# A change to a kernel

A Trainium2 kernel in raw Bass for eight cores. Each change is traced through the code before it is run; then its result is given, and at the end why.

## The inputs

From the reference program:

~~~python
kernel_name = 'mk_recurrent_d1_jaxref_2048_e7dc9e'
def setup_inputs(seed: int = 0):
    np.random.seed(seed)
    _w = jnp.asarray
    def _L0_attn_setup():
        import jax, jax.numpy as jnp
        import numpy as np
        import math
        DIM = 2048
        NUM_HEADS = 32
        HEAD_DIM = DIM // NUM_HEADS
        SEQ_LEN = 2048
        BATCH = 2
        ROPE_BASE = 10000.0
        def apply_rope(inputs, positions):
            head_dim = inputs.shape[-1]
            fraction = 2.0 * jnp.arange(head_dim // 2, dtype=inputs.dtype) / head_dim
            timescale = ROPE_BASE ** fraction
            sinusoid = positions[:, None] / timescale[None, None, :]
            sinusoid = sinusoid[..., None]
            sin = jnp.sin(sinusoid)
            cos = jnp.cos(sinusoid)
            first, second = jnp.split(inputs, 2, axis=-1)
            return jnp.concatenate([first * cos - second * sin, second * cos + first * sin], axis=-1)
        key = jax.random.key(seed)
        ks = jax.random.split(key, 9)
        s = 0.02
        inp = {'x': jax.random.normal(ks[0], (BATCH, SEQ_LEN, DIM), dtype=jnp.float32), 'wq_w': jax.random.normal(ks[1], (DIM, DIM), dtype=jnp.float32) * s, 'wq_b': jnp.zeros((DIM,), dtype=jnp.float32), 'wk_w': jax.random.normal(ks[2], (DIM, DIM), dtype=jnp.float32) * s, 'wk_b': jnp.zeros((DIM,), dtype=jnp.float32), 'wv_w': jax.random.normal(ks[3], (DIM, DIM), dtype=jnp.float32) * s, 'wv_b': jnp.zeros((DIM,), dtype=jnp.float32), 'wo_w': jax.random.normal(ks[4], (DIM, DIM), dtype=jnp.float32) * s, 'wo_b': jnp.zeros((DIM,), dtype=jnp.float32)}
        return inp
    _L0_attn_in = _L0_attn_setup()
    def _L0_ffn_setup():
        import jax, jax.numpy as jnp
        import numpy as np
        EPS = 1e-08
        def _quantize(w):
            gamma = jnp.mean(jnp.abs(w))
            return jnp.clip(jnp.round(w / (gamma + EPS)), -1.0, 1.0)
        def _bitlinear(x, w):
            return jnp.matmul(x, _quantize(w).T)
        key = jax.random.key(seed)
        k1, k2, k3, k4 = jax.random.split(key, 4)
        d, h = (2048, 5632)
        x = jax.random.normal(k1, (4, 2048, d), dtype=jnp.float32)
        w1 = jax.random.normal(k2, (h, d), dtype=jnp.float32)
        w2 = jax.random.normal(k3, (h, d), dtype=jnp.float32)
        w3 = jax.random.normal(k4, (d, h), dtype=jnp.float32)
        return {'x': x, 'w1': w1, 'w2': w2, 'w3': w3}
    _L0_ffn_in = _L0_ffn_setup()
    _d = {
        "L0_attn_x": _L0_attn_in["x"],
        "L0_attn_wq_w": _L0_attn_in["wq_w"],
        "L0_attn_wq_b": _L0_attn_in["wq_b"],
        "L0_attn_wk_w": _L0_attn_in["wk_w"],
        "L0_attn_wk_b": _L0_attn_in["wk_b"],
        "L0_attn_wv_w": _L0_attn_in["wv_w"],
        "L0_attn_wv_b": _L0_attn_in["wv_b"],
        "L0_attn_wo_w": _L0_attn_in["wo_w"],
        "L0_attn_wo_b": _L0_attn_in["wo_b"],
        "L0_ffn_w1": _L0_ffn_in["w1"],
        "L0_ffn_w2": _L0_ffn_in["w2"],
        "L0_ffn_w3": _L0_ffn_in["w3"],
    }
    _x0 = _d["L0_attn_x"]
    _d["L0_attn_x"] = jax.random.normal(jax.random.fold_in(jax.random.key(seed), 1), (8, 2048, 2048), dtype=_x0.dtype)
    del _x0
    return _d
~~~

## The kernel

This version passes the check below. Parts that the changes do not touch are left out, as marked.

~~~python
import contextlib
import numpy as np
import ml_dtypes
import concourse.bass as bass
import concourse.mybir as mybir
from concourse.bass_utils import run_bass_kernel_spmd
F32 = mybir.dt.float32
BF16 = mybir.dt.bfloat16
FP8 = mybir.dt.float8e4
AF = mybir.ActivationFunctionType
ALU = mybir.AluOpType
AX = mybir.AxisListType
L, D, H, NH = 2048, 2048, 5632, 32
LT, DT, HT, NP = L // 128, D // 128, H // 128, NH // 2
SPP = 20
NS = NP * SPP
NG = 2 * HT * 2
STEP = [(qb, kt0, kt0 == 0, kt0 + 2 == 4 * qb + 4) for qb in range(4) for kt0 in range(0, 4 * qb + 4, 2)]
BLOCK_END = {}
for _p in range(NP):
    for _i, _s in enumerate(STEP):
        if _s[3]:
# ... lines 23 to 65 stand in the diff
for _r, (_kind, _p, _a) in enumerate(RING):
    if _kind in "qk" and len(_kind) == 1:
        PIECE[_kind, _p, _a] = len(PIECE)
ROTS = {s: [] for s in range(NS + 4)}
for _s in range(NS):
    for _r in ENDS[_s]:
        if RING[_r][0] in ("q", "k"):
            ROTS[_s + 2].append(RING[_r])
GAM = {}
for _s in range(NS):
    if (_s // SPP) % 4 and _s % SPP not in (9, 13, 16, 17) and len(GAM) < NG:
        GAM[_s] = len(GAM)
assert len(GAM) == NG
# ... lines 79 to 98 left out
def build_nc():
    nc = bass.Bass("TRN2", target_bir_lowering=False, detect_race_conditions=False)
    def ext(name, sh, dt=F32):
        return nc.dram_tensor(name, sh, dt, kind="ExternalInput")
    def internal(name, sh, dt):
        return nc.dram_tensor(name, sh, dt, kind="Internal")
# ... lines 105 to 107 left out
    wo_in = ext("wo", [NP * 128, D])
    w1_in, w2_in = ext("w1", [HT * 128, DT * 128]), ext("w2", [HT * 128, DT * 128])
    w3_in = ext("w3", [HT * 128, D])
    bqk_in = ext("bqk", [128, 2 * NP])
    bv_in, bo_in = ext("bv", [1, D]), ext("bo", [1, D])
    rope_in = ext("rope", [NP * 128, 2 * L], BF16)
    cb_in = ext("cb", [128, 320], BF16)
    cf_in = ext("cf", [128, 256])
    out_t = nc.dram_tensor("out", [L, D], F32, kind="ExternalOutput")
    ctx_d = internal("ctx_d", [NP * 128, L], BF16)
    sum_d = internal("sum_d", [2, 2048], F32)
    rec_d = internal("rec_d", [2, 1024], F32)
    s_d = internal("s_d", [L, D], BF16)
    hid_d = internal("hid_d", [8 * 128, HT * 256], BF16)
    es = contextlib.ExitStack()
    def sem(name):
        return es.enter_context(nc.semaphore(name))
    def sems(name, n):
        return [sem(f"{name}{i}") for i in range(n)]
    def sb(name, sh, dt):
        return es.enter_context(nc.sbuf_tensor(name, sh, dt))
# ... lines 129 to 135 stand in the diff
    th = sb("th", [128, 3], F32)
    nth = sb("nth", [128, 3], F32)
    nmx = sb("nmx", [128, 2], F32)
    mx = sb("mx", [1, 4], F32)
    pr = sb("pr", [1, 2], F32)
    rt = sb("rt", [1, 2], F32)
# ... lines 142 to 148 stand in the diff
    TOP = nc.sbuf_top
    BASE = TOP - 204800
    def at(name, sh, dt, off):
        return nc.alloc_sbuf_tensor_at(name, sh, dt, offset=BASE + off)
    nc.sbuf_top = BASE
    XNT = at("XNT", [128, DT * L], BF16, 0)
    VB = [at(f"VB{i}", [128, LT * 512], BF16, 65536 + i * 16384) for i in range(2)]
    WV = at("WV", [128, DT * 512], BF16, 98304)
    WQK = [at(f"WQK{i}", [128, 2 * DT * 128], BF16, 114688 + i * 8192) for i in range(2)]
    RAW = at("RAW", [128, 2 * L], BF16, 131072)
    SWP = at("SWP", [128, L], BF16, 139264)
    ROT0 = at("ROT0", [128, 2 * L], BF16, 143360)
    CTXO = [at(f"CTXO{i}", [128, 512], BF16, 151552 + i * 1024) for i in range(2)]
# ... lines 162 to 169 stand in the diff
    SQ = [at(f"SQ{i}", [128, L], BF16, 196608 + i * 4096) for i in range(2)]
    XB = [at(f"XB{i}", [128, D], F32, o) for i, o in enumerate((81920, 90112, 155648, 163840, 180224))]
    XNB = [at(f"XNB{i}", [128, D], BF16, 172032 + i * 4096) for i in range(2)]
    LNJ = at("LNJ", [128, D], BF16, 151552)
    WO_PLACE = ([98304 + i * 4096 for i in range(4)] + [65536 + i * 4096 for i in range(4)]
                + [114688 + i * 4096 for i in range(4)] + [131072, 135168, 143360, 147456])
    WO = [at(f"WO{i}", [128, D], BF16, o) for i, o in enumerate(WO_PLACE)]
    BO = at("BO", [128, D], BF16, 139264)
    CTXL = [at(f"CTXL{i}", [128, NP * 256], BF16, o) for i, o in enumerate((188416, 81920, 90112))]
    SOUT = [at(f"SOUT{i}", [128, 1024], BF16, 196608 + i * 2048) for i in range(4)]
    W3R = at("W3R", [128, HT * D], FP8, 65536)
    WST = [at(f"WST{i}", [128, 2048], F32, 155648 + i * 8192) for i in range(3)]
    T8 = [at(f"T8_{i}", [128, 2 * DT * 128], FP8, 180224 + i * 4096) for i in range(2)]
    HIDS = [at(f"HIDS{i}", [128, 512], BF16, 188416 + i * 1024) for i in range(8)]
    SIG = [at(f"SIG{i}", [128, 512], BF16, 196608 + i * 1024) for i in range(4)]
    GJ = at("GJ", [128, 2048], BF16, 200704)
    HL = [at(f"HL{i}", [128, HT * 256], BF16, o) for i, o in enumerate((155648, 0, 22528))]
    XT = [at(f"XT{i}", [128, 1024], F32, 45056 + i * 4096) for i in range(4)]
    ST = [at(f"ST{i}", [128, 1024], BF16, 61440 + i * 2048) for i in range(2)]
    OT = [at(f"OT{i}", [128, 1024], F32, 180224 + i * 4096) for i in range(2)]
    GT = [at(f"GT{i}", [128, 1024], BF16, 196608 + i * 2048) for i in range(2)]
# ... lines 191 to 193 left out
    pT = banks([(f"pT{i}", [128, 1024], BF16) for i in range(4)])
    psA, psB, R0, R1, CX, SM = banks([("psA", [128, 1024], F32), ("psB", [128, 1024], F32),
                                      ("R0", [128, 512], F32), ("R1", [128, 512], F32),
                                      ("CX", [128, 512], F32), ("SM", [128, 512], F32)])
# ... lines 198 to 209 stand in the diff
    p_x1, p_up, p_dn = sem("p_x1"), sem("p_up"), sem("p_dn")
    a_st, a_sum, a_std, a_exp, a_sig, a_g3, a_g = (sem("a_st"), sem("a_sum"), sem("a_std"), sem("a_exp"),
                                                   sem("a_sig"), sem("a_g3"), sem("a_g"))
    v_init, v_nm, v_rs, v_xn, v_xnt = sem("v_init"), sem("v_nm"), sem("v_rs"), sem("v_xn"), sem("v_xnt")
    v_ring, v_sq, v_rm, v_rot, v_pr = sem("v_ring"), sem("v_sq"), sem("v_rm"), sem("v_rot"), sem("v_pr")
    v_mask, v_zero, v_cev, v_sev, v_ra, v_rcp, v_scl = (sem("v_mask"), sem("v_zero"), sem("v_cev"),
                                                        sem("v_sev"), sem("v_ra"), sem("v_rcp"), sem("v_scl"))
    v_gam, v_gs, v_th, v_oev, v_qg, v_q = (sem("v_gam"), sem("v_gs"), sem("v_th"), sem("v_oev"), sem("v_qg"),
                                           sem("v_q"))
    v_up, v_gm, v_out = sem("v_up"), sem("v_gm"), sem("v_out")
    o_rt = sem("o_rt")
# ... lines 221 to 223 left out
    def sync_program(e):
        def load_x(t):
            e.dma_start(out=XB[t % 5][:, :], in_=x_in.ap()[t * 128:(t + 1) * 128, :]).then_inc(l_x[t % 5], 16)
        def swaps(kind, p, lb):
            n = PIECE[kind, p, lb]
            e.wait_ge(v_ring, USE[kind, p, lb] + 1)
            if n >= 4:
                e.wait_ge(v_rot, n - 3)
            c = (n % 4) * 512
            for q in range(4):
                src = (q ^ 1) * 32
                e.dma_start(out=SWP[q * 32:q * 32 + 32, c:c + 512],
                            in_=RAW[src:src + 32, rot_cols(kind, lb)]).then_inc(l_swp[n % 4], 16)
        def load_tab(p):
# ... lines 238 to 279 stand in the diff
                e.dma_start(out=ctx_d.ap()[p * 128:(p + 1) * 128, qb * 512:(qb + 1) * 512],
                            in_=CTXO[b % 2][:, :]).then_inc(s_ctx[qb], 16)
        def load_ctx(c):
            e.wait_ge(s_ctx[c // 2], 16 * NP)
            if c == 0:
                e.wait_ge(v_rot, 8 * NP)
            elif c < 3:
                e.wait_ge(p_pv, NS)
            else:
                e.wait_ge(p_o, 4 * (c - 2))
            e.dma_start(out=bass.AP(CTXL[c % 3], 0, [[NP * 256, 128], [256, NP], [1, 256]]),
                        in_=bass.AP(ctx_d, c * 256, [[L, 128], [128 * L, NP], [1, 256]])).then_inc(l_ctx[c % 3], 16)
        def load_stage(k):
# ... lines 293 to 298 left out
            src = {"w1": w1_in, "w2": w2_in, "g3": w3_in, "w3": w3_in}[what]
            e.dma_start(out=WST[k % 3][:, :], in_=src.ap()[j * 128:(j + 1) * 128, :]).then_inc(l_st[k % 3], 16)
        for t in range(5):
            load_x(t)
        for lt in range(LT):
            if lt + 5 < LT:
                e.wait_ge(v_xn, lt + 1)
                load_x(lt + 5)
            if lt in (6, 10, 14):
                swaps("q", 0, (lt - 6) // 4)
                swaps("k", 0, (lt - 6) // 4)
        swaps("q", 0, 3)
        swaps("k", 0, 3)
# ... lines 312 to 323 stand in the diff
            if s % SPP == SPP - 1 and s // SPP + 2 < NP:
                load_tab(s // SPP + 2)
            if s == NS - 1:
                load_ctx(0)
        for k in range(32):
            if k >= 1:
                block_steps(NS + k)
# ... lines 331 to 333 left out
            if k == 3:
                e.wait_ge(p_s, 2 * NS)
                load_stage(0)
                load_stage(1)
            if k == 9:
                e.wait_ge(v_scl, 4 * NP)
# ... lines 340 to 363 left out
        for n in range(33):
# ... lines 365 to 369 left out
            lt, c0, w = (n // 2, (n % 2) * 1024, 1024) if n < 31 else (15, 1024 + (n - 31) * 512, 512)
            e.wait_ge(v_out, n + 1)
            e.dma_start(out=out_t.ap()[lt * 128:(lt + 1) * 128, c0:c0 + w], in_=OT[n % 2][:, 0:w]
                        ).then_inc(s_out[n % 2], 16)
        e.wait_ge(s_out[0], 16 * 17)
# ... lines 375 to 384 stand in the diff
                e.wait_ge(a_sum, t)
            if t >= 2:
                e.wait_ge(a_st, t - 1)
            e.activation(LNJ[:, :], XB[t % 5][:, :], AF.Copy, accum_out=st[:, 6 * t:6 * t + 1]).then_inc(a_sum, 1)
        e.wait_ge(v_init, 2)
        total(0)
        for t in range(LT):
            if t + 1 < LT:
# ... lines 393 to 395 left out
            e.wait_ge(a_sum, min(t + 2, LT))
# ... lines 397 to 399 left out
            e.activation(st[:, c + 3:c + 4], st[:, c + 2:c + 3], AF.Sqrt, bias=eps[:, :], scale=1.0 / D
                         ).then_inc(a_std, 1)
        for s in range(NS):
            p = s // SPP
            qb, kt0, first, last = STEP[s % SPP]
            if s % SPP == 0:
                e.wait_ge(v_ring, USE["b2", p, 0] + 1)
            if s >= 2:
                e.wait_ge(p_pv, s - 1)
            for h in range(2):
                e.wait_ge(p_s, 2 * s + 1 + h)
                src, dst = PSC[h][:, :], PB[s % 2][:, h * 1024:(h + 1) * 1024]
                if last:
                    src = bass.AP(PSC[h], 256, [[1024, 128], [512, 2], [1, 256]])
                    dst = bass.AP(PB[s % 2], h * 1024 + 256, [[2048, 128], [512, 2], [1, 256]])
                g = 2 * (p % 2) + h
                e.activation(dst, src, AF.Exp, bias=negm[:, g:g + 1], scale=0.125).then_inc(a_exp, 1)
        for n in range(32):
            lt, nh = n // 2, n % 2
# ... lines 419 to 423 left out
        for ht in range(HT):
            g3 = [k for k in TILES_OF[ht] if STAGE[k][0] == "g3"]
            for lb in range(4):
# ... lines 427 to 432 left out
                for k in g3[lb - 1:lb] if lb else []:
# ... lines 434 to 437 left out
                    e.activation(GJ[:, :], WST[k % 3][:, :], AF.Abs, accum_out=gacc[:, NG + j:NG + j + 1]
# ... lines 439 to 443 left out
            if n >= 2:
                e.wait_ge(v_gm, n - 1)
            e.activation(GT[n % 2][:, 0:w], PP[min(n, 31) % 4][:, c0:c0 + w], AF.Silu).then_inc(a_g, 1)
# ... lines 447 to 456 stand in the diff
                    e.wait_ge(l_wv, 32 * (p + 1))
            if kind in ("q", "k"):
                w = (kind == "k") * DT * 128
                for dt in range(a, b):
                    t = e.matmul(bank[:, :], WQK[p % 2][:, w + dt * 128:w + dt * 128 + 128],
                                 XNT[:, dt * L + n * 512:dt * L + n * 512 + 512],
                                 start=(dt == 0), stop=(dt == DT - 1))
                if b == DT:
                    t.then_inc(p_ring, 1)
            elif kind == "V":
                for dt in range(a, b):
                    t = e.matmul(bank[:, :], XNT[:, dt * L + n * 128:dt * L + n * 128 + 128],
                                 WV[:, dt * 512:(dt + 1) * 512], start=(dt == 0), stop=(dt == DT - 1))
                if b == DT:
                    t.then_inc(p_ring, 1)
            elif kind in ("nq", "nk"):
                m = kind[1]
                e.wait_ge(v_sq, PIECE[m, p, 3] + 1)
                for lb in range(4):
                    t = e.matmul(bank[lb * 32:lb * 32 + 32, :], blk,
# ... lines 477 to 482 stand in the diff
                                 start=True, stop=True)
                t.then_inc(p_ring, 1)
            else:
                e.wait_ge(o_rt, p + 1)
                e.matmul(bank[:, 0:2], ones_f[0:1, :], rt[:, :], start=True, stop=True).then_inc(p_ring, 1)
        def scores(s):
            p = s // SPP
            qb, kt0, first, last = STEP[s % SPP]
            rt_ = ROT[p % 2]
            if s % SPP == 0:
                e.wait_ge(v_rot, 8 * (p + 1))
            for j in range(2):
                d = max(0, kt0 + j - 4 * qb) * 128
                c0 = 0 if qb == 0 and kt0 == 0 else d
                for h in range(2):
# ... lines 498 to 503 left out
                    if j == 1:
                        t.then_inc(p_s, 1)
        def context(s):
# ... lines 507 to 512 left out
            if first:
                if qb == 0:
                    e.wait_ge(v_zero, p + 1)
                    e.wait_ge(v_ring, USE["V", p // 4, 15] + 1)
                if s >= 1:
                    e.wait_ge(v_cev, 4 * p + qb)
                    e.wait_ge(v_sev, 4 * p + qb)
            v = VB[(p // 4) % 2]
            for j in range(2):
                c0 = max(0, kt0 + j - 4 * qb) * 128
                for h in range(2):
                    for q in range(2):
                        o = h * 64 + q * 32
                        vo = (kt0 + j) * 512 + (p % 4) * 128 + o
                        e.matmul(CX[o:o + 32, c0:512], v[:, vo:vo + 32],
                                 PB[s % 2][:, h * 1024 + j * 512 + c0:h * 1024 + (j + 1) * 512],
                                 start=(first and j == 0), stop=(last and j == 1))
            for h in range(2):
                for j in range(2):
                    c0 = 0 if qb == 0 and first else max(0, kt0 + j - 4 * qb) * 128
                    o = h * 64 + j * 32
                    t = e.matmul(SM[o:o + 32, c0:512], ones32,
# ... lines 535 to 541 stand in the diff
                if lt >= 2:
                    e.wait_ge(v_xnt, 2 * (lt - 2) + hf + 1)
                for j in range(8):
                    dt = hf * 8 + j
                    t = e.transpose(pT[2 * (lt % 2) + hf][:, j * 128:(j + 1) * 128],
# ... lines 547 to 556 stand in the diff
                ring_use(r, a, b)
            if s >= 1:
                context(s - 1)
            if s + 1 < NS:
                scores(s + 1)
        def out_item(n):
            lt, nh = n // 2, n % 2
            if n == 0:
                e.wait_ge(v_ring, NR)
                e.wait_ge(l_wo, 16 * 16)
            elif n < 3:
                e.wait_ge(a_exp, 2 * NS)
            else:
                e.wait_ge(v_oev, n - 2)
            c = lt // 2
            e.wait_ge(l_ctx[c % 3], 16 * (c // 3 + 1))
            for p in range(NP):
                for q in range(2):
                    o = nh * 1024 + q * 512
                    t = e.matmul(POS[n % 3][:, q * 512:(q + 1) * 512],
                                 CTXL[c % 3][:, p * 256 + (lt % 2) * 128:p * 256 + (lt % 2) * 128 + 128],
# ... lines 578 to 581 left out
        for n in range(1, 32):
            out_item(n)
            if n == 3:
                e.wait_ge(v_gs, 2)
                e.wait_ge(v_sev, 4 * NP)
                e.matmul(SM[:, 0:2], ones_f, gs[:, 0:2], start=True, stop=True).then_inc(p_th, 1)
        for it in range(4 * HT):
# ... lines 589 to 609 left out
        for n in range(32):
            lt, nh = n // 2, n % 2
# ... lines 612 to 634 left out
    def dve_program(e):
        e.memset(eps[:, :], 1e-5).then_inc(v_init, 1)
        e.memset(half[:, :], 0.5).then_inc(v_init, 1)
        def mean(t):
            c = 6 * t
            e.wait_ge(a_sum, t + 1)
            e.tensor_scalar(st[:, c + 1:c + 2], st[:, c:c + 1], -1.0 / D, None, ALU.mult).then_inc(v_nm, 1)
        def normalise(t):
# ... lines 643 to 646 left out
            e.tensor_tensor(st[:, c + 5:c + 6], st[:, c + 1:c + 2], st[:, c + 4:c + 5], ALU.mult).then_inc(v_rs, 1)
            e.wait_ge(v_rs, 2 * t + 2)
            if t >= 2:
                e.wait_ge(p_tr, 2 * (t - 1))
            e.tensor_scalar(XNB[t % 2][:, :], XB[t % 5][:, :], st[:, c + 4:c + 5], st[:, c + 5:c + 6],
                            ALU.mult, ALU.add).then_inc(v_xn, 1)
        def turned(t):
            for hf in range(2):
                e.wait_ge(p_tr, 2 * t + hf + 1)
                dst = bass.AP(XNT, hf * 8 * L + t * 128, [[DT * L, 128], [L, 8], [1, 128]])
                src = bass.AP(pT[2 * (t % 2) + hf], 0, [[1024, 128], [128, 8], [1, 128]])
# ... lines 658 to 668 stand in the diff
                                ).then_inc(v_ring, 1)
                e.wait_ge(v_ring, r + 1)
                e.tensor_tensor(SQ[kind == "k"][:, n * 512:(n + 1) * 512], RAW[:, rot_cols(kind, n)],
# ... lines 672 to 683 stand in the diff
                e.tensor_reduce(nmx[:, i:i + 1], bank[:, :], AX.X, ALU.max).then_inc(v_ring, 1)
            elif kind == "b1":
                e.tensor_reduce(mx[:, :], bass.AP(bank, 0, [[512, 1], [128, 2], [16, 2], [32, 4]]),
                                AX.X, ALU.max).then_inc(v_ring, 1)
                e.wait_ge(v_ring, r + 1)
                e.tensor_tensor(pr[:, :], mx[:, 0:2], mx[:, 2:4], ALU.mult).then_inc(v_pr, 1)
            else:
                if p >= 2:
                    e.wait_ge(a_exp, 2 * SPP * (p - 1))
                g = 2 * (p % 2)
                e.tensor_scalar(negm[:, g:g + 2], bank[:, 0:2], -0.125, None, ALU.mult).then_inc(v_ring, 1)
        def rotate(kind, p, lb):
            n = PIECE[kind, p, lb]
            c = (n % 4) * 512
# ... lines 698 to 704 stand in the diff
            e.tensor_tensor(SWP[:, c:c + 512], SWP[:, c:c + 512], TAB[:, L + lb * 512:L + (lb + 1) * 512],
                            ALU.mult).then_inc(v_rm, 1)
            e.wait_ge(v_rm, 2 * n + 2)
# ... lines 708 to 738 stand in the diff
            qb, kt0, first, last = STEP[s % SPP]
            d0 = (kt0 - 4 * qb) * 128
            e.wait_ge(a_exp, 2 * s + 2)
# ... lines 742 to 747 stand in the diff
        def quantise(k):
            what, j = STAGE[k]
            n = NQ_TO[k]
            mi = {"w1": 0, "w2": 1, "w3": 2}[what]
            if what == "w3":
                dst = W3R[:, j * D:(j + 1) * D]
# ... lines 754 to 761 left out
            e.scalar_tensor_tensor(dst, WST[k % 3][:, :], nth[:, mi:mi + 1], dst, ALU.is_le, ALU.subtract,
                                   saturate=False).then_inc(v_q, 1)
        def threshold(src, mi, w):
# ... lines 765 to 771 stand in the diff
                mean(t + 1)
# ... lines 773 to 793 stand in the diff
            for r in ENDS[s]:
                ring_out(r)
            if s in MASKS_TO:
                mask(s)
            for piece in ROTS[s]:
                rotate(*piece)
            if s in GAM:
                c = GAM[s]
                e.wait_ge(l_g[c % 2], 16 * (c // 2 + 1))
                e.tensor_reduce(gacc[:, c:c + 1], GST[c % 2][:, :], AX.X, ALU.add, apply_absolute_value=True
                                ).then_inc(v_gam, 1)
        e.wait_ge(l_bo, 16)
        for n in range(32):
            nh = n % 2
            block_steps(NS + n)
# ... lines 809 to 811 left out
            e.tensor_tensor(SOUT[n % 4][:, :], POS[n % 3][:, :], BO[:, nh * 1024:(nh + 1) * 1024], ALU.add
                            ).then_inc(v_oev, 1)
            if n == 2:
                e.wait_ge(v_gam, NG)
# ... lines 816 to 824 left out
        for ht in range(HT):
# ... lines 826 to 844 left out
            if ht == 21:
                e.wait_ge(a_g3, HT)
                e.tensor_reduce(gs[:, 2:3], gacc[:, NG:NG + HT], AX.X, ALU.add).then_inc(v_gs, 1)
        for n in range(33):
# ... lines 849 to 855 left out
            e.tensor_tensor(OT[n % 2][:, 0:w], GT[n % 2][:, 0:w], ST[m % 2][:, c0:c0 + w], ALU.mult
# ... lines 857 to 859 left out
            e.tensor_tensor(OT[n % 2][:, 0:w], OT[n % 2][:, 0:w], XT[m % 4][:, c0:c0 + w], ALU.add
                            ).then_inc(v_out, 1)
    def pool_program(e):
        def load_wqk(p):
            for m in range(2):
                w = m * DT * 128
# ... lines 866 to 871 stand in the diff
        def load_wo(p):
            e.dma_start(out=WO[p][:, :], in_=wo_in.ap()[p * 128:(p + 1) * 128, :]).then_inc(l_wo, 16)
        def root(p):
            e.wait_ge(v_pr, p + 1)
            if p == 0:
                e.wait_ge(v_init, 2)
# ... lines 878 to 913 stand in the diff
            e.dma_start(out=bass.AP(hid_d, 2 * lb * 128 * HT * 256 + ht * 256,
                                    [[HT * 256, 128], [128 * HT * 256, 2], [1, 256]]),
                        in_=bass.AP(HIDS[it % 8], 0, [[512, 128], [256, 2], [1, 256]])).then_inc(s_hid[it % 8], 16)
        e.wait_ge(p_up, 4 * HT + 1)
        for n in range(32):
            lt, c0 = n // 2, (n % 2) * 1024
            if n >= 4:
                e.wait_ge(v_out, n - 3)
            e.dma_start(out=XT[n % 4][:, :], in_=x_in.ap()[lt * 128:(lt + 1) * 128, c0:c0 + 1024]
# ... lines 923 to 925 left out
            e.dma_start(out=ST[n % 2][:, :], in_=s_d.ap()[lt * 128:(lt + 1) * 128, c0:c0 + 1024]
# ... lines 927 to 934 left out
def make_consts():
# ... lines 936 to 947 left out
    cb = np.zeros((128, 320), np.float32)
# ... lines 949 to 953 left out
    cf = np.concatenate([np.eye(128), np.ones((128, 128))], 1).astype(np.float32)
    return rope.reshape(NP * 128, 2 * L).astype(ml_dtypes.bfloat16), cb.astype(ml_dtypes.bfloat16), cf
def make_in_maps(x_all, wq, bq, wk, bk, wv, bv, wo, bo, w1, w2, w3, n_cores):
# ... lines 957 to 960 left out
    rope, cb, cf = make_consts()
# ... lines 962 to 985 left out
~~~

## The check

Each version is built for the chip and then run in the instruction-level simulator with its race detector on. The run must end, and the outputs must be finite and agree with the reference within bounds. A version can fail by a data race, a semaphore race, a deadlock, NaN or inf, wrong values, a read of memory that it has not written, or a refusal by the build. The simulator fills memory that was never written with NaN and refuses most reads of bytes that still belong to an earlier tile. The race detector takes semaphore waits and drains, with what follows from them, as order. Queue order serves between TensorE's matmuls and transposes, except in the row-tile case below; on another engine it does not order a compute instruction's write after an earlier compute instruction's read, whatever the distance. It also counts as data races, when nothing orders them, two engines on one PSUM bank and 32-partition quadrant, reads included; two matmuls from different row tiles of one tiling mode into one bank and quadrant; and two Pool instructions in which different Q7 cores both read or both write the same 16 partitions, the cores being counted from each operand's start partition. A wait on an engine's compute instruction covers its earlier compute instructions. Most reads of SBUF or PSUM bytes last written under another tensor's name are refused, padding included.

## Change 1, to the kernel above

~~~diff
--- before.py
+++ after.py
@@ -23,43 +23,68 @@
             BLOCK_END[_p * SPP + _i] = 4 * _p + _s[0]
 DIAG = [i for i in range(NS) if STEP[i % SPP][1] >= 4 * STEP[i % SPP][0]]
 MASKS_TO = {s: n + 1 for n, s in enumerate(DIAG)}
-RING = []
+RING, BANK, BEFORE = [], [], []
+_last, _next = [-1, -1], 0
+def _use(kind, p, a, bank):
+    RING.append((kind, p, a))
+    BANK.append(bank)
+    BEFORE.append(-1)
+    return len(RING) - 1
+def _follow(r):
+    BEFORE[r] = _last[BANK[r]]
+    _last[BANK[r]] = r
+def _item(kind, p, a, norm=None):
+    global _next
+    b, _next = _next, 1 - _next
+    if norm is None:
+        r = _use(kind, p, a, b)
+        _follow(r)
+        return [(r, 0, DT)]
+    rn = _use(norm[0], norm[1], 0, 1 - b)
+    r = _use(kind, p, a, b)
+    _follow(r)
+    _follow(rn)
+    return [(r, 0, DT // 2), (rn, 0, 1), (r, DT // 2, DT)]
 PRE = {}
-def _use(kind, p, a):
-    RING.append((kind, p, a))
-    return len(RING) - 1
 for _lt in range(LT):
     PRE[_lt] = []
     if _lt >= 1 and _lt % 4 == 0:
-        PRE[_lt] += [_use("q", 0, _lt // 4 - 1), _use("k", 0, _lt // 4 - 1)]
+        PRE[_lt] += _item("q", 0, _lt // 4 - 1) + _item("k", 0, _lt // 4 - 1)
     if 1 <= _lt <= 10:
-        PRE[_lt].append(_use("V", 0, _lt - 1))
-PRE[LT - 1] += [_use("q", 0, 3), _use("k", 0, 3), _use("V", 0, 10), _use("nq", 0, 0), _use("V", 0, 11),
-                _use("nk", 0, 0), _use("V", 0, 12), _use("b1", 0, 0), _use("V", 0, 13), _use("b2", 0, 0),
-                _use("V", 0, 14), _use("V", 0, 15)]
+        PRE[_lt] += _item("V", 0, _lt - 1)
+PRE[LT - 1] += (_item("q", 0, 3) + _item("k", 0, 3) + _item("V", 0, 10, ("nq", 0)) + _item("V", 0, 11, ("nk", 0))
+                + _item("V", 0, 12, ("b1", 0)) + _item("V", 0, 13, ("b2", 0)) + _item("V", 0, 14)
+                + _item("V", 0, 15))
 FILL = {s: [] for s in range(NS)}
 ENDS = {s: [] for s in range(NS)}
 for _p in range(NP - 1):
     _v = _p < 12
-    seq = [("q", 0), ("q", 1), ("q", 2), ("q", 3), ("k", 0), ("nq", 0), ("k", 1), ("k", 2), ("k", 3)]
+    _n, _g, _k = _p + 1, _p // 4 + 1, (_p % 4) * 4
+    seq = [_item("q", _n, 0), _item("q", _n, 1), _item("q", _n, 2), _item("q", _n, 3), _item("k", _n, 0),
+           _item("k", _n, 1, ("nq", _n)), _item("k", _n, 2), _item("k", _n, 3)]
     if _v:
-        seq += [("V", 0), ("nk", 0), ("V", 1), ("b1", 0), ("V", 2), ("b2", 0), ("V", 3)]
-    else:
-        seq += [("nk", 0), ("b1", 0), ("b2", 0)]
+        seq += [_item("V", _g, _k, ("nk", _n)), _item("V", _g, _k + 1, ("b1", _n)),
+                _item("V", _g, _k + 2, ("b2", _n)), _item("V", _g, _k + 3)]
     _x = 0
-    for _kind, _a in seq:
-        if _kind == "V":
-            _r = _use("V", _p // 4 + 1, (_p % 4) * 4 + _a)
+    for _r, _a, _b in [piece for item in seq for piece in item]:
+        if RING[_r][0] in ("q", "k", "V"):
+            _at = [(_x + u) * SPP // 192 if _v else (_x + u) * 17 // 128 for u in range(_b - _a)]
+            _x += _b - _a
         else:
-            _r = _use(_kind, _p + 1, _a)
-        if _kind in "qkV":
-            _at = [(_x + u) * SPP // 192 if _v else (_x + u) * 17 // 128 for u in range(DT)]
-            _x += DT
-        else:
-            _at = [_x * SPP // 192] if _v else [{"nq": _at[-1], "nk": 17, "b1": 18, "b2": 19}[_kind]]
+            _at = [_x * SPP // 192 if _v else _x * 17 // 128]
         for _i in sorted(set(_at)):
-            FILL[_p * SPP + _i].append((_r, _at.index(_i), _at.index(_i) + _at.count(_i)))
-        ENDS[_p * SPP + _at[-1]].append(_r)
+            FILL[_p * SPP + _i].append((_r, _a + _at.index(_i), _a + _at.index(_i) + _at.count(_i)))
+        if _b in (1, DT):
+            ENDS[_p * SPP + _at[-1]].append(_r)
+    if not _v:
+        for _i, _kind in ((17, "nk"), (18, "b1"), (19, "b2")):
+            _r = _use(_kind, _n, 0, _next)
+            _next = 1 - _next
+            _follow(_r)
+            FILL[_p * SPP + _i].append((_r, 0, 1))
+            ENDS[_p * SPP + _i].append(_r)
+def ends_of(pieces):
+    return [r for r, a, b in pieces if b in (1, DT)]
 NR = len(RING)
 USE = {u: r for r, u in enumerate(RING)}
 PIECE = {}
@@ -129,7 +154,8 @@
     cb = sb("cb_s", [128, 320], BF16)
     cf = sb("cf_s", [128, 256], F32)
     bqk = sb("bqk_s", [128, 2 * NP], F32)
-    bv = sb("bv_s", [128, D], BF16)
+    bv = [sb(f"bv_s{i}", [128, 512], BF16) for i in range(2)]
+    sums1 = sb("SUMS1", [128, 512], F32)
     st = sb("st", [128, 6 * LT], F32)
     gacc = sb("gacc", [128, NG + HT], F32)
     gs = sb("gs", [128, 3], F32)
@@ -142,7 +168,7 @@
     half = sb("half", [1, 2], F32)
     eps = sb("eps", [128, 1], F32)
     negm = sb("negm", [128, 4], F32)
-    rsm = sb("rsm", [128, 16], F32)
+    rsm = sb("rsm", [128, 32], F32)
     rec = sb("rec", [128, 16], F32)
     ident, tri_o, blk, ones32 = cb[:, 0:128], 128, cb[:, 256:288], cb[:, 288:320]
     ident_f, ones_f = cf[:, 0:128], cf[:, 128:256]
@@ -162,8 +188,8 @@
     ROT1 = at("ROT1", [128, 2 * L], BF16, 155648)
     ROT = [ROT0, ROT1]
     PB = [at(f"PB{i}", [128, 2048], BF16, 163840 + i * 4096) for i in range(2)]
-    CTXS = [at(f"CTXS{i}", [128, 512], F32, 172032 + i * 2048) for i in range(2)]
-    SUMS = at("SUMS", [128, 512], F32, 176128)
+    CTXS = [at(f"CTXS{i}", [128, 512], F32, o) for i, o in enumerate((172032, 174080, 153600))]
+    SUMS = [at("SUMS0", [128, 512], F32, 176128), sums1]
     RB = at("RB", [128, 512], F32, 178176)
     GST = [at(f"GST{i}", [128, 1024], F32, 180224 + i * 4096) for i in range(2)]
     TAB = at("TAB", [128, 2 * L], BF16, 188416)
@@ -198,12 +224,13 @@
     PSC, R = [psA, psB], [R0, R1]
     PP = banks([(f"PP{i}", [128, 1024], F32) for i in range(4)])
     POS = [PP[2], PP[0], PP[1]]
-    l_c, l_bv, l_bo, l_x = sem("l_c"), sem("l_bv"), sem("l_bo"), sems("l_x", 5)
+    l_cb, l_cf, l_bq, l_bv, l_bo, l_x = sem("l_cb"), sem("l_cf"), sem("l_bq"), sem("l_bv"), sem("l_bo"), sems("l_x", 5)
     l_wqk, l_wv, l_wo = sems("l_wqk", 2), sem("l_wv"), sem("l_wo")
-    l_tab, l_swp, l_g = sem("l_tab"), sems("l_swp", 4), sems("l_g", 2)
+    l_tab0, l_tab, l_swp, l_g = (sem("l_tab0"), sem("l_tab"), sems("l_swp", 4),
+                                        sems("l_g", 2))
     l_ctx, l_st, l_hl, l_hlf = sems("l_ctx", 3), sems("l_st", 3), sems("l_hl", 3), sem("l_hlf")
     l_xt, l_s = sems("l_xt", 4), sems("l_s", 2)
-    h_1, h_2, h_3, h_4 = sem("h_1"), sem("h_2"), sem("h_3"), sem("h_4")
+    h_1, h_2, h_3, h_4 = sems("h_1", 2), sems("h_2", 2), sems("h_3", 2), sems("h_4", 2)
     s_ctx, s_s, s_hid, s_out = sems("s_ctx", 4), sems("s_s", 4), sems("s_hid", 8), sems("s_out", 2)
     p_tr, p_ring, p_s, p_pv, p_o, p_th = (sem("p_tr"), sem("p_ring"), sem("p_s"), sem("p_pv"), sem("p_o"),
                                           sem("p_th"))
@@ -238,42 +265,34 @@
             if p >= 1:
                 e.wait_ge(v_rot, 8 * p)
             e.dma_start(out=TAB[:, :], in_=rope_in.ap()[p * 128:(p + 1) * 128, :]).then_inc(l_tab, 16)
-        def load_g(c):
-            if c >= 2:
-                e.wait_ge(v_gam, c - 1)
-            src = (w1_in, w2_in)[c // (2 * HT)]
-            r = (c % (2 * HT)) // 2
-            e.dma_start(out=GST[c % 2][:, :],
-                        in_=src.ap()[r * 128:(r + 1) * 128, (c % 2) * 1024:(c % 2) * 1024 + 1024]
-                        ).then_inc(l_g[c % 2], 16)
         def block_steps(s):
             b = BLOCK_END.get(s - 3)
             if b is not None:
                 e.wait_ge(v_sev, b + 1)
                 e.dma_start(out=sum_d.ap()[b % 2:b % 2 + 1, :].rearrange("a (g c) -> (a g) c", g=4),
-                            in_=bass.AP(SUMS, 0, [[32 * 512, 4], [1, 512]])).then_inc(h_1, 16)
+                            in_=bass.AP(SUMS[b % 2], 0, [[32 * 512, 4], [1, 512]])).then_inc(h_1[b % 2], 16)
             b = BLOCK_END.get(s - 4)
             if b is not None:
-                e.wait_ge(h_1, 16 * (b + 1))
-                if b >= 1:
-                    e.wait_ge(v_ra, b)
-                e.dma_start(out=bass.AP(rsm, 0, [[16, 128], [4, 4], [1, 4]]),
-                            in_=bass.AP(sum_d, (b % 2) * 2048, [[4, 128], [512, 4], [1, 4]])).then_inc(h_2, 16)
-            b = BLOCK_END.get(s - 6)
+                e.wait_ge(h_1[b % 2], 16 * (b // 2 + 1))
+                if b >= 2:
+                    e.wait_ge(v_ra, b - 1)
+                e.dma_start(out=bass.AP(rsm, (b % 2) * 16, [[32, 128], [4, 4], [1, 4]]),
+                            in_=bass.AP(sum_d, (b % 2) * 2048, [[4, 128], [512, 4], [1, 4]])).then_inc(h_2[b % 2], 16)
+            b = BLOCK_END.get(s - 7)
             if b is not None:
                 e.wait_ge(v_rcp, b + 1)
                 e.dma_start(out=bass.AP(rec_d, (b % 2) * 1024, [[4, 128], [512, 2], [1, 4]]),
-                            in_=bass.AP(rec, (b % 2) * 8, [[16, 128], [4, 2], [1, 4]])).then_inc(h_3, 16)
-            b = BLOCK_END.get(s - 7)
+                            in_=bass.AP(rec, (b % 2) * 8, [[16, 128], [4, 2], [1, 4]])).then_inc(h_3[b % 2], 16)
+            b = BLOCK_END.get(s - 8)
             if b is not None:
-                e.wait_ge(h_3, 16 * (b + 1))
+                e.wait_ge(h_3[b % 2], 16 * (b // 2 + 1))
                 if b >= 1:
                     e.wait_ge(v_scl, b)
                 for h in range(2):
                     e.dma_start(out=RB[h * 64:h * 64 + 64, :],
                                 in_=bass.AP(rec_d, (b % 2) * 1024 + h * 512, [[0, 64], [1, 512]])
-                                ).then_inc(h_4, 16)
-            b = BLOCK_END.get(s - 9)
+                                ).then_inc(h_4[b % 2], 16)
+            b = BLOCK_END.get(s - 11)
             if b is not None:
                 e.wait_ge(v_scl, b + 1)
                 p, qb = b // 4, b % 4
@@ -312,12 +331,6 @@
         load_tab(1)
         for s in range(NS + 1):
             block_steps(s)
-            if s - 1 in GAM and GAM[s - 1] + 2 < NG:
-                load_g(GAM[s - 1] + 2)
-            if s == SPP - 4:
-                e.wait_ge(p_tr, 2 * LT)
-                load_g(0)
-                load_g(1)
             for r in ENDS.get(s, []):
                 if RING[r][0] in ("q", "k"):
                     swaps(*RING[r])
@@ -375,10 +388,9 @@
         e.wait_ge(s_out[1], 16 * 16)
         e.nop()
     def act_program(e):
-        e.dma_start(out=cb[:, :], in_=cb_in.ap()).then_inc(l_c, 16)
-        e.dma_start(out=cf[:, :], in_=cf_in.ap()).then_inc(l_c, 16)
-        e.dma_start(out=bqk[:, :], in_=bqk_in.ap()).then_inc(l_c, 16)
-        e.dma_start(out=TAB[:, :], in_=rope_in.ap()[0:128, :]).then_inc(l_tab, 16)
+        e.dma_start(out=cb[:, :], in_=cb_in.ap()).then_inc(l_cb, 16)
+        e.dma_start(out=bqk[:, :], in_=bqk_in.ap()).then_inc(l_bq, 16)
+        e.dma_start(out=cf[:, :], in_=cf_in.ap()).then_inc(l_cf, 16)
         def total(t):
             e.wait_ge(l_x[t % 5], 16 * (t // 5 + 1))
             if t >= 1:
@@ -447,10 +459,10 @@
     def pe_program(e):
         def ring_use(r, a, b):
             kind, p, n = RING[r]
-            bank = R[r % 2]
+            bank = R[BANK[r]]
             if a == 0:
-                if r >= 2:
-                    e.wait_ge(v_ring, r - 1)
+                if BEFORE[r] >= 0:
+                    e.wait_ge(v_ring, BEFORE[r] + 1)
                 if kind == "q" and n == 0:
                     e.wait_ge(l_wqk[p % 2], 32 * (p // 2 + 1))
                 if kind == "V" and n == 0:
@@ -477,6 +489,7 @@
                                  SQ[m == "k"][:, lb * 512:(lb + 1) * 512], start=True, stop=True)
                 t.then_inc(p_ring, 1)
             elif kind == "b1":
+                e.wait_ge(l_cf, 16)
                 e.wait_ge(v_ring, USE["nk", p, 0] + 1)
                 for i in range(2):
                     t = e.matmul(bank[0:1, i * 128:(i + 1) * 128], nmx[:, i:i + 1], ident_f,
@@ -535,7 +548,7 @@
                                  PB[s % 2][:, h * 1024 + j * 512 + c0:h * 1024 + (j + 1) * 512],
                                  start=first, stop=last)
             t.then_inc(p_pv, 1)
-        e.wait_ge(l_c, 48)
+        e.wait_ge(l_cb, 16)
         for lt in range(LT):
             e.wait_ge(v_xn, lt + 1)
             for hf in range(2):
@@ -547,10 +560,10 @@
                                     XNB[lt % 2][:, dt * 128:(dt + 1) * 128], ident)
                 t.then_inc(p_tr, 1)
             e.wait_ge(v_xnt, 2 * lt)
-            for r in PRE[lt]:
-                if lt == LT - 1 and r == PRE[lt][0]:
-                    e.wait_ge(v_xnt, 2 * LT)
-                ring_use(r, 0, DT if RING[r][0] in "qkV" else 1)
+            if lt == LT - 1:
+                e.wait_ge(v_xnt, 2 * LT)
+            for r, a, b in PRE[lt]:
+                ring_use(r, a, b)
         scores(0)
         for s in range(NS):
             for r, a, b in FILL[s]:
@@ -658,11 +671,12 @@
                 e.tensor_copy(dst, src).then_inc(v_xnt, 1)
         def ring_out(r):
             kind, p, n = RING[r]
-            bank = R[r % 2]
+            bank = R[BANK[r]]
             e.wait_ge(p_ring, r + 1)
             if kind in ("q", "k"):
                 b = (kind == "k") * NP + p
-                no = PIECE[kind, p, n]
+                if p == 0:
+                    e.wait_ge(l_bq, 16)
                 if p >= 1:
                     e.wait_ge(v_rot, PIECE[kind, p - 1, n] + 1)
                 e.tensor_scalar(RAW[:, rot_cols(kind, n)], bank[:, :], bqk[:, b:b + 1], None, ALU.add
@@ -672,12 +686,12 @@
                                 RAW[:, rot_cols(kind, n)], ALU.mult).then_inc(v_sq, 1)
             elif kind == "V":
                 if n == 0:
-                    e.wait_ge(l_bv, 16)
+                    e.wait_ge(l_bv, 16 * (p + 1))
                     if p == 1:
                         e.wait_ge(v_xn, LT)
                     if p >= 2:
                         e.wait_ge(p_pv, 4 * SPP * (p - 1))
-                e.tensor_tensor(VB[p % 2][:, n * 512:(n + 1) * 512], bank[:, :], bv[:, p * 512:(p + 1) * 512],
+                e.tensor_tensor(VB[p % 2][:, n * 512:(n + 1) * 512], bank[:, :], bv[p % 2][:, :],
                                 ALU.add).then_inc(v_ring, 1)
             elif kind in ("nq", "nk"):
                 i = int(kind == "nk")
@@ -698,7 +712,10 @@
             cols = rot_cols(kind, lb)
             if lb == 0 and p >= 2:
                 e.wait_ge(p_s, 2 * SPP * (p - 1))
-            e.wait_ge(l_tab, 16 * (p + 1))
+            if p == 0:
+                e.wait_ge(l_tab0, 16)
+            else:
+                e.wait_ge(l_tab, 16 * p)
             e.wait_ge(l_swp[n % 4], 64 * (n // 4 + 1))
             e.tensor_tensor(ROT[p % 2][:, cols], RAW[:, cols], TAB[:, lb * 512:(lb + 1) * 512], ALU.mult
                             ).then_inc(v_rm, 1)
@@ -708,31 +725,31 @@
             e.tensor_tensor(ROT[p % 2][:, cols], ROT[p % 2][:, cols], SWP[:, c:c + 512], ALU.add
                             ).then_inc(v_rot, 1)
         def block_steps(s):
-            b = BLOCK_END.get(s - 8)
+            b = BLOCK_END.get(s - 10)
             if b is not None:
-                e.wait_ge(h_4, 32 * (b + 1))
+                e.wait_ge(h_4[b % 2], 32 * (b // 2 + 1))
                 if b >= 2:
                     q = b - 2
                     e.wait_ge(s_ctx[q % 4], 16 * (q // 4 + 1))
-                e.tensor_tensor(CTXO[b % 2][:, :], CTXS[b % 2][:, :], RB[:, :], ALU.mult).then_inc(v_scl, 1)
+                e.tensor_tensor(CTXO[b % 2][:, :], CTXS[b % 3][:, :], RB[:, :], ALU.mult).then_inc(v_scl, 1)
             b = BLOCK_END.get(s - 2)
             if b is not None:
                 e.wait_ge(p_pv, s - 1)
+                if b >= 3:
+                    e.wait_ge(v_scl, b - 2)
+                e.tensor_copy(CTXS[b % 3][:, :], CX[:, :]).then_inc(v_cev, 1)
                 if b >= 2:
-                    e.wait_ge(v_scl, b - 1)
-                e.tensor_copy(CTXS[b % 2][:, :], CX[:, :]).then_inc(v_cev, 1)
-                if b >= 1:
-                    e.wait_ge(h_1, 16 * b)
-                e.tensor_copy(SUMS[:, :], SM[:, :]).then_inc(v_sev, 1)
-            b = BLOCK_END.get(s - 5)
+                    e.wait_ge(h_1[b % 2], 16 * (b // 2))
+                e.tensor_copy(SUMS[b % 2][:, :], SM[:, :]).then_inc(v_sev, 1)
+            b = BLOCK_END.get(s - 6)
             if b is not None:
-                e.wait_ge(h_2, 16 * (b + 1))
+                e.wait_ge(h_2[b % 2], 16 * (b // 2 + 1))
                 if b >= 2:
-                    e.wait_ge(h_3, 16 * (b - 1))
+                    e.wait_ge(h_3[b % 2], 16 * (b // 2))
                 o = (b % 2) * 8
                 e.tensor_tensor(bass.AP(rec, o, [[16, 128], [4, 2], [1, 4]]),
-                                bass.AP(rsm, 0, [[16, 128], [8, 2], [1, 4]]),
-                                bass.AP(rsm, 4, [[16, 128], [8, 2], [1, 4]]), ALU.add).then_inc(v_ra, 1)
+                                bass.AP(rsm, 2 * o, [[32, 128], [8, 2], [1, 4]]),
+                                bass.AP(rsm, 2 * o + 4, [[32, 128], [8, 2], [1, 4]]), ALU.add).then_inc(v_ra, 1)
                 e.wait_ge(v_ra, b + 1)
                 e.reciprocal(rec[:, o:o + 8], rec[:, o:o + 8]).then_inc(v_rcp, 1)
         def mask(s):
@@ -742,6 +759,8 @@
             if qb == 0 and first:
                 z = bass.AP(PB[s % 2], 512, [[2048, 128], [1024, 2], [1, 128]])
                 e.memset(z, 0.0).then_inc(v_zero, 1)
+            if s == 0:
+                e.wait_ge(l_cb, 16)
             m = bass.AP(PB[s % 2], d0, [[2048, 128], [1024, 2], [640, 2], [1, 128]])
             tri = bass.AP(cb, tri_o, [[320, 128], [0, 2], [0, 2], [1, 128]])
             e.tensor_tensor(m, m, tri, ALU.mult).then_inc(v_mask, 1)
@@ -765,7 +784,6 @@
             e.tensor_scalar(th[:, mi:mi + w], src, 0.5 / (H * D), 0.5e-8, ALU.mult, ALU.add).then_inc(v_th, 1)
             e.wait_ge(v_th, 1 + 2 * (mi // 2))
             e.tensor_scalar(nth[:, mi:mi + w], th[:, mi:mi + w], -1.0, None, ALU.mult).then_inc(v_th, 1)
-        e.wait_ge(l_c, 48)
         mean(0)
         for t in range(LT):
             if t + 1 < LT:
@@ -773,21 +791,19 @@
             normalise(t)
             if t >= 1:
                 turned(t - 1)
-                for r in PRE[t - 1]:
+                for r in ends_of(PRE[t - 1]):
                     ring_out(r)
             if t in (7, 11, 15):
                 rotate("q", 0, (t - 7) // 4)
                 rotate("k", 0, (t - 7) // 4)
         turned(LT - 1)
-        late = PRE[LT - 1]
-        for r in late[:3]:
+        late = ends_of(PRE[LT - 1])
+        for r in late[:4]:
             ring_out(r)
-        ring_out(late[3])
         rotate("q", 0, 3)
-        for r in late[4:6]:
-            ring_out(r)
+        ring_out(late[4])
         rotate("k", 0, 3)
-        for r in late[6:]:
+        for r in late[5:]:
             ring_out(r)
         for s in range(NS):
             block_steps(s)
@@ -866,6 +882,7 @@
                 e.dma_start(out=WQK[p % 2][:, w:w + DT * 128],
                             in_=wqk_in.ap()[p * 128:(p + 1) * 128, w:w + DT * 128]).then_inc(l_wqk[p % 2], 16)
         def load_wv(g):
+            e.dma_start(out=bv[g % 2][:, :], in_=bass.AP(bv_in, g * 512, [[0, 128], [1, 512]])).then_inc(l_bv, 16)
             for hf in range(2):
                 e.dma_start(out=WV[:, hf * 4096:(hf + 1) * 4096],
                             in_=wv_in.ap()[g * 128:(g + 1) * 128, hf * 4096:(hf + 1) * 4096]).then_inc(l_wv, 16)
@@ -878,36 +895,54 @@
             else:
                 e.wait_ge(p_ring, USE["b2", p - 1, 0] + 1)
             e.tensor_tensor(rt[:, :], pr[:, :], half[:, :], ALU.pow).then_inc(o_rt, 1)
+        def load_g(c):
+            if c >= 2:
+                e.wait_ge(v_gam, c - 1)
+            src = (w1_in, w2_in)[c // (2 * HT)]
+            r = (c % (2 * HT)) // 2
+            e.dma_start(out=GST[c % 2][:, :],
+                        in_=src.ap()[r * 128:(r + 1) * 128, (c % 2) * 1024:(c % 2) * 1024 + 1024]
+                        ).then_inc(l_g[c % 2], 16)
         load_wv(0)
         load_wqk(0)
-        e.dma_start(out=bv[:, :], in_=bass.AP(bv_in, 0, [[0, 128], [1, D]])).then_inc(l_bv, 16)
+        e.dma_start(out=TAB[:, :], in_=rope_in.ap()[0:128, :]).then_inc(l_tab0, 16)
+        e.wait_ge(v_xn, 8)
         load_wqk(1)
         root(0)
-        for p in range(NP):
-            if p + 2 < NP:
-                e.wait_ge(p_ring, USE["k", p, 3] + 1)
-                load_wqk(p + 2)
-            if p % 4 == 0 and p // 4 + 1 < 4:
-                e.wait_ge(p_ring, USE["V", p // 4, 15] + 1)
-                load_wv(p // 4 + 1)
-            if p == 12:
-                e.wait_ge(p_ring, USE["V", 3, 15] + 1)
-                for i in range(4):
-                    load_wo(i)
-                e.wait_ge(p_pv, 12 * SPP)
-                for i in range(4, 8):
-                    load_wo(i)
-            if p == 15:
-                e.wait_ge(p_ring, NR)
-                for i in range(8, 12):
-                    load_wo(i)
-                e.wait_ge(v_rot, 8 * NP)
-                e.wait_ge(p_s, 2 * 15 * SPP)
-                for i in range(12, 16):
-                    load_wo(i)
-                e.dma_start(out=BO[:, :], in_=bass.AP(bo_in, 0, [[0, 128], [1, D]])).then_inc(l_bo, 16)
-            if p + 1 < NP:
-                root(p + 1)
+        for s in range(NS):
+            p = s // SPP
+            if s % SPP == 0:
+                if p + 2 < NP:
+                    e.wait_ge(p_ring, USE["k", p, 3] + 1)
+                    load_wqk(p + 2)
+                if p % 4 == 0 and p // 4 + 1 < 4:
+                    e.wait_ge(p_ring, USE["V", p // 4, 15] + 1)
+                    load_wv(p // 4 + 1)
+                if p == 12:
+                    e.wait_ge(p_ring, USE["V", 3, 15] + 1)
+                    for i in range(4):
+                        load_wo(i)
+                    e.wait_ge(p_pv, 12 * SPP)
+                    for i in range(4, 8):
+                        load_wo(i)
+                if p == 15:
+                    e.wait_ge(p_ring, NR)
+                    for i in range(8, 12):
+                        load_wo(i)
+                    e.wait_ge(v_rot, 8 * NP)
+                    e.wait_ge(p_s, 2 * 15 * SPP)
+                    for i in range(12, 16):
+                        load_wo(i)
+                    e.dma_start(out=BO[:, :], in_=bass.AP(bo_in, 0, [[0, 128], [1, D]])).then_inc(l_bo, 16)
+            if s == SPP - 4:
+                e.wait_ge(p_tr, 2 * LT)
+                load_g(0)
+                load_g(1)
+            for r in ENDS[s]:
+                if RING[r][0] == "b1":
+                    root(RING[r][1])
+            if s in GAM and GAM[s] + 2 < NG:
+                load_g(GAM[s] + 2)
         for it in range(4 * HT):
             ht, lb = it // 4, it % 4
             e.wait_ge(v_up, unit(it) + 1)
~~~

### Trace

1. The diff, hunk by hunk.
 - Tables: `RING` gains `BANK` and `BEFORE`. `_item` splits a q/k/V use around a norm use in the other bank of R0/R1. `PRE`, `FILL` and `ENDS` are rebuilt.
 - SBUF: `bv` becomes two [128,512] tiles, `sums1` is new, `rsm` has 32 columns, `CTXS` has three slots (third at 153600), `SUMS` has two.
 - Semaphores: `l_c` splits into `l_cb`, `l_cf`, `l_bq`; `l_tab0` is new; `h_1`..`h_4` become pairs.
 - SP: `load_g` leaves; the block chain runs at offsets 3, 4, 7, 8, 11.
 - ACT: constants are reordered; the first TAB load goes to Pool.
 - PE: bank and wait come from the tables; `l_cf` is awaited in b1.
 - DVE: evacuation at +2, sum at +6, scale at +10; new waits on `l_bq`, `l_cb`, `l_bv`, `l_tab0`.
 - Pool: bv slices, TAB, a loop over s, roots at b1, `load_g`.

2. Does index order still match completion order? `_item` calls `_use` for the norm before the main use, and yields `(r,0,8),(rn,0,1),(r,8,16)`. First such case: nq has the lower index, V10 the next. PE increments `p_ring` for nq, then for V10 at `b == DT`. `ends_of` admits `b in (1, DT)`, so DVE evacuates nq, then V10. `p_ring >= r+1` and `v_ring` remain exact counts.

3. Can a bank be overwritten early, or a partial sum be cleared? With V10 in bank b, nq goes to 1-b and its `BEFORE` is the previous item there. V11 starts in 1-b with `BEFORE` = nq, so it waits for nq's evacuation. Two open groups never share a bank. The Trainium skill says a first matmul clears the bits of its own 2 KiB bank only, so V10's first half survives. DVE reads the norm bank while PE fills the other one: no collision.

4. Does a norm wait for something behind it? With V work, q3 ends at unit 63, step 6; nq sits at unit 88, step 9. k3 ends at step 13, nk is at 14 (136·20//192), b1 at 15, b2 at 17. Without V, k3 ends at 16 and nk, b1 and b2 stand at 17, 18, 19. Each needs DVE or Pool work from an earlier step. In the prologue, `late` is q3, k3, nq, V10, nk, V11, b1, V12, ...; `late[:4]`, q rotation, `late[4]`, k rotation keeps that order. No cycle.

5. Constants. PE's first ident read follows `l_cb` 16; `ident_f` and `ones_f` follow `l_cf` in b1, before b2. `bqk` is read after `l_bq`. DVE's first `tri` read is mask(0), after `if s == 0: e.wait_ge(l_cb, 16)`. TAB for pair 0 has `l_tab0`; pair p waits 16·p on `l_tab`, matching loads 1..p, each issued after `v_rot` 8p.

6. `bv` reuse: could g=2 overwrite bv[0] during reads for group 0? Pool waits `p_ring` for V(1,15); PE reached it only after `v_ring` values covering group 0. The waits 16, 32, 48, 64 on `l_bv` fit one load per group, and each next load follows the previous group's wait.

7. The block chain. Ends are 1, 5, 11, 19, 21, 25, 31, 39; two-block gaps are at least 6, three-block gaps at least 12.
 - SUMS b: DVE waits `h_1[b%2] >= 16*(b//2)`; for b=2 that is 16, the store of block 0. SP issued it at step 4, DVE writes at 13.
 - sum_d row reuse: the store of b follows `v_sev` b+1. The sum of b-2, which waited h_2, stands at end+6, before end(b)+2 >= end(b-2)+8.
 - rsm: the load of b waits `v_ra` b-1, so block b-2 has been read. Columns are 16(b%2)..+15; the reads at 2·o and 2·o+4 with step 8 pair the same two partial sums.
 - rec: `h_3[b%2] >= 16*(b//2)` covers b-2's store. rec_d: the scale of b-2 at +10 precedes the reciprocal of b at >= +12, and SP waits `v_rcp`.
 - RB is single: h_4 of b waits `v_scl` b. At the tight pair (19, 21), SP step 29 waits for DVE step 29, whose first action is that scale, needing only SP step 27.
 - CTXS[b%3]: `v_scl >= b-2` means b-3 was scaled, at end+10 against an evacuation at >= end+14. No self-wait runs ahead of its increment.
 - h_4 counts two DMAs per block: 32·(b//2+1). Correct.

8. The third CTXS occupies 153600 to 155648. CTXO ends at 153600 and ROT1 starts at 155648. LNJ covers it earlier; ACT's writes there precede the sqrt increments in the normalisation chain that PE and DVE follow. Evacuation writes all 128×512 from CX, whose four 32-row strips are all filled. W3R ends at 155648 and covers it later; its last reader, block 62, scales at step 321, and SP's `v_scl` 64 wait comes before stage 2's load.

9. Tail. Block 63 ends at 319: DVE evacuates at 321, SP stores at 322, loads at 323, DVE sums at 325, SP 326 and 327, DVE scales at 329, SP stores at 330. SP at k=9 waits `v_scl` 64, which DVE gives at the start of n=9. Context chunk 6 needs the store at k=10; its `p_o` bound is 16, but the loop lines that place it, and those placing DVE's first quantisation, are left out.

10. Pool. GST covers XB4; `p_tr` 32 implies normalisation, hence the sums, are done. Load c waits `v_gam` c-1, the reduction of c-2. GAM uses pairs 1–3, 5–7, 9–11, 13, 14, exactly 176. `root` precedes `load_g` within a step, and b2 comes two steps after b1 (one without V), so Pool waiting for DVE's step cannot starve it. At s=300, `p_ring` NR and `v_rot` 128 are reached by step 299. Pool's DMAs may cast fp32 to bf16, which the Trainium skill permits from GpSimd only.

11. Space. Small tensors, rounded to 32 bytes: 640+1024+128+2048+2048+384+896, ten at 32, 128, 64 = 7680. Beneath 204800 that gives 212480, against about 212992 usable. Growth is 64 bytes. Seven more semaphores stay below the 256 on the core, of which some are reserved.

12. No fault was met. The riskiest new access is the shared RB chain with its later scale; `if b >= 1: e.wait_ge(v_scl, b)` closes it. The residual risk is the unseen tail placement. The forecast is that the check passes.

Verdict before the run: it passes the check (chance of passing: 83 in 100).

### Result

The version passed the check. It also gave the right result on a Trainium2 chip.

## Why change 1 passed

A near version failed with a semaphore race:

~~~text
SemaphoreRace: SP (I-320) increments semaphore 139:h_2 from 64 to 80 and is not ordered after DVE (I-25465)'s wait for it >= 64, which can be met by SP (I-303) (incremented it to 64) and also by this update: on hardware the wait may pass after either.
~~~

From that version to this one (the hunks that bear on the fault; 2 others are left out):

~~~diff
--- before.py
+++ after.py
@@ -231,5 +231,5 @@
     l_ctx, l_st, l_hl, l_hlf = sems("l_ctx", 3), sems("l_st", 3), sems("l_hl", 3), sem("l_hlf")
     l_xt, l_s = sems("l_xt", 4), sems("l_s", 2)
-    h_1, h_2, h_3, h_4 = sem("h_1"), sem("h_2"), sem("h_3"), sem("h_4")
+    h_1, h_2, h_3, h_4 = sems("h_1", 2), sems("h_2", 2), sems("h_3", 2), sems("h_4", 2)
     s_ctx, s_s, s_hid, s_out = sems("s_ctx", 4), sems("s_s", 4), sems("s_hid", 8), sems("s_out", 2)
     p_tr, p_ring, p_s, p_pv, p_o, p_th = (sem("p_tr"), sem("p_ring"), sem("p_s"), sem("p_pv"), sem("p_o"),
@@ -271,20 +271,20 @@
                 e.wait_ge(v_sev, b + 1)
                 e.dma_start(out=sum_d.ap()[b % 2:b % 2 + 1, :].rearrange("a (g c) -> (a g) c", g=4),
-                            in_=bass.AP(SUMS[b % 2], 0, [[32 * 512, 4], [1, 512]])).then_inc(h_1, 16)
+                            in_=bass.AP(SUMS[b % 2], 0, [[32 * 512, 4], [1, 512]])).then_inc(h_1[b % 2], 16)
             b = BLOCK_END.get(s - 4)
             if b is not None:
-                e.wait_ge(h_1, 16 * (b + 1))
+                e.wait_ge(h_1[b % 2], 16 * (b // 2 + 1))
                 if b >= 2:
                     e.wait_ge(v_ra, b - 1)
                 e.dma_start(out=bass.AP(rsm, (b % 2) * 16, [[32, 128], [4, 4], [1, 4]]),
-                            in_=bass.AP(sum_d, (b % 2) * 2048, [[4, 128], [512, 4], [1, 4]])).then_inc(h_2, 16)
+                            in_=bass.AP(sum_d, (b % 2) * 2048, [[4, 128], [512, 4], [1, 4]])).then_inc(h_2[b % 2], 16)
             b = BLOCK_END.get(s - 7)
             if b is not None:
                 e.wait_ge(v_rcp, b + 1)
                 e.dma_start(out=bass.AP(rec_d, (b % 2) * 1024, [[4, 128], [512, 2], [1, 4]]),
-                            in_=bass.AP(rec, (b % 2) * 8, [[16, 128], [4, 2], [1, 4]])).then_inc(h_3, 16)
+                            in_=bass.AP(rec, (b % 2) * 8, [[16, 128], [4, 2], [1, 4]])).then_inc(h_3[b % 2], 16)
             b = BLOCK_END.get(s - 8)
             if b is not None:
-                e.wait_ge(h_3, 16 * (b + 1))
+                e.wait_ge(h_3[b % 2], 16 * (b // 2 + 1))
                 if b >= 1:
                     e.wait_ge(v_scl, b)
@@ -740,11 +740,11 @@
                 e.tensor_copy(CTXS[b % 3][:, :], CX[:, :]).then_inc(v_cev, 1)
                 if b >= 2:
-                    e.wait_ge(h_1, 16 * (b - 1))
+                    e.wait_ge(h_1[b % 2], 16 * (b // 2))
                 e.tensor_copy(SUMS[b % 2][:, :], SM[:, :]).then_inc(v_sev, 1)
             b = BLOCK_END.get(s - 6)
             if b is not None:
-                e.wait_ge(h_2, 16 * (b + 1))
+                e.wait_ge(h_2[b % 2], 16 * (b // 2 + 1))
                 if b >= 2:
-                    e.wait_ge(h_3, 16 * (b - 1))
+                    e.wait_ge(h_3[b % 2], 16 * (b // 2))
                 o = (b % 2) * 8
                 e.tensor_tensor(bass.AP(rec, o, [[16, 128], [4, 2], [1, 4]]),
~~~

The easiest break is the signalling of the rsm loads. With two halves of rsm, SP's load of block b has for DVE's sums only `e.wait_ge(v_ra, b - 1)` of its own, beside its wait on `h_1`, so where blocks b-1 and b end two steps apart it may be issued before DVE has passed its wait for block b-1. Blocks 3 and 4 end at steps 19 and 21. DVE sums block 3 at step 25, and SP issues block 4's load at its own step 25, needing of DVE's sums only `v_ra` 3, which is blocks 0 to 2.

In the near version both loads count on one `h_2`. DVE waits for 16·(3+1) = 64 for block 3, and block 4's load raises 64 to 80, ordered neither after that wait nor after the increment of block 3's load, which the wait counts. The message prints those values; tying them to blocks 3 and 4 follows from the code.

Here `h_2[b % 2]` separates them: block 3 waits for 32 on `h_2[1]`, block 4 raises `h_2[0]`. Block 5, next on `h_2[1]`, waits for `v_ra` 4, which follows DVE's wait for block 3.

The rule that decides is the one behind the message: an increment that a wait does not count must be ordered after that wait or after the increments that the wait counts. The Trainium skill's DMA page gives the hardware ground: two DMAs in flight on one semaphore can fill a wait early. The kernel before the change had one `h_2` but waited `v_ra` b, so block 4's load followed block 3's sum.

The trace in hindsight. The forecast was right. Step 7 decided it by counting the block chain. It showed that "the load of b waits `v_ra` b-1, so block b-2 has been read", which protects the data in rsm. It did not ask whether block b's increment could meet DVE's wait for block b-1, the point on which the near version failed, so the pairing of `h_2` was listed in step 1 but never given as a reason.

Step 8's "stage 2's load" and the placements that step 9 names at its end rest on left-out lines; the pass settles those placements for the simulator, and the result reports a right output on the chip.

To carry over. When a buffer is doubled and the producer's wait is relaxed by one block, check whether its next DMA increment can reach the consumer's pending wait on a shared semaphore, as well as whether the bytes are free.
